# A change to a kernel

A Trainium2 kernel in Tile for eight cores. Each change is traced through the code before it is run; then its result is given, and at the end why.

## The inputs

From the reference program:

~~~python
kernel_name = 'mk_adaln_d1_jaxref_r2_9c056e'
~~~

The reference program's inputs, by name, type and shape, before any split over the cores:

~~~text
L0_attn_x: bfloat16 [8, 1024, 512]
L0_attn_wq: bfloat16 [4, 512, 128]
L0_attn_wk: bfloat16 [4, 512, 128]
L0_attn_wv: bfloat16 [4, 512, 128]
L0_attn_wo: bfloat16 [512, 512]
L0_ffn_W1: bfloat16 [512, 2048]
L0_ffn_b1: bfloat16 [2048]
L0_ffn_W2: bfloat16 [2048, 512]
L0_ffn_b2: bfloat16 [512]
L0_c: bfloat16 [8, 512]
L0_wmod: bfloat16 [512, 3072]
~~~

## The kernel

This version passes the check below.

~~~python
import numpy as np
import ml_dtypes
from concourse import bass, mybir
from concourse.libnrt import (
    PhysicalAddress,
    get_dma_mask_from_physical,
    logical_to_physical_core_id,
)
AF = mybir.ActivationFunctionType
ALU = mybir.AluOpType
AX = mybir.AxisListType
BF = mybir.dt.bfloat16
F32 = mybir.dt.float32
I32 = mybir.dt.int32
P = 128
T, D, NH, DH, INTER = 1024, 512, 4, 128, 2048
RC_LO, RC_HI = 1e-25, 1e20
NT = T // P
ALL = ("core_a", "core_b", "hbm")
POOL = mybir.EngineType.Pool
PE = mybir.EngineType.PE
ACT = mybir.EngineType.Activation
DVE = mybir.EngineType.DVE
SP = mybir.EngineType.SP
def input_shard_spec():
    return {"L0_attn_x": (ALL, None, None), "L0_c": (ALL, None)}
def _rope_tables():
    half = 32
    dims = np.arange(half, dtype=np.float32)
    freqs = np.power(np.float32(10000.0), -dims / np.float32(half)).astype(np.float32)
    rad = np.arange(T, dtype=np.float32)[None, :] * freqs[:, None]
    tab = np.stack([np.cos(rad), np.sin(rad)], axis=1)
    tab = np.tile(tab, (4, 1, 1))
    return np.ascontiguousarray(tab.astype(ml_dtypes.bfloat16))
def kernel(tc, ins, outs):
    nc = tc.nc
    x_in, c_in = ins["L0_attn_x"], ins["L0_c"]
    out = outs[0]
    tab_dram = nc.inline_tensor(_rope_tables(), name="rope_tab")
    per = tc.sbuf_pool(name="per", bufs=1)
    psum = tc.psum_pool(name="psum", bufs=1)
    with per as per, psum as psum:
        def pt(shape, dt, tag, bufs, name=None):
            return psum.tile(shape, dt, tag=tag, bufs=bufs, name=name or tag)
        def mm_tile():
            return pt([P, 512], F32, "mm", 3)
        x_sb = per.tile([P, NT, D], BF, name="x_sb")
        wo_sb = per.tile([P, NH, D], BF, name="wo_sb")
        w1_sb = per.tile([P, 4, INTER], BF, name="w1_sb")
        w2_sb = per.tile([P, 16, D], BF, name="w2_sb")
        b1_raw = per.tile([P, 16], BF, name="b1_raw")
        b1_sb = per.tile([P, 16], F32, name="b1_sb")
        b2_sb = per.tile([P, D], BF, name="b2_sb")
        ident = per.tile([P, P], BF, name="ident")
        ones = per.tile([P, P], BF, name="ones")
        modc = per.tile([P, 24], F32, name="modc")
        gaB = per.tile([P, D], BF, name="gaB")
        gbB = per.tile([P, D], BF, name="gbB")
        b2g = per.tile([P, D], F32, name="b2g")
        x1 = per.tile([P, NT, D], F32, name="x1")
        oT = per.tile([P, NH, T], BF, name="oT")
        out_sb = per.tile([P, NT, D], BF, name="out_sb")
        early = tc.sbuf_pool(name="early", bufs=1)
        with early as early:
            w_raw = early.tile([P, 2, NH, 4, DH], BF, tag="PT", bufs=2, name="w_raw")
            wk_raw, wq_raw = w_raw[:, 0], w_raw[:, 1]
            wv_raw = early.tile([P, NH, 4, DH], BF, name="wv_raw")
            wmod = [per.tile([P, 4, D], BF, tag="hT", bufs=2, name="wmod0"), early.tile([P, 4, D], BF, tag="PT", bufs=2, name="wmod1")]
            c_sb = early.tile([P, 4], BF, name="c_sb")
            tab = early.tile([P, 2, T], BF, name="tab")
            xv = x_in[0].rearrange("(t p) d -> p t d", p=P)
            wmv = ins["L0_wmod"].rearrange("(p k) n -> p k n", k=4)
            def load_w(raw, nm, eng):
                eng.dma_start(out=raw, in_=ins[nm].rearrange("h (p k) e -> p h k e", k=4))
            nc.sync.dma_start(out=x_sb[:, 0:1, :], in_=xv[:, 0:1, :])
            nc.sync.dma_start(out=c_sb[:], in_=c_in[0].rearrange("(p k) -> p k", k=4))
            nc.sync.dma_start(out=x_sb[:, 1:2, :], in_=xv[:, 1:2, :])
            nc.sync.dma_start(out=x_sb[:, 2:4, :], in_=xv[:, 2:4, :])
            nc.sync.dma_start(out=wmod[0][:], in_=wmv[:, :, 0:D])
            nc.sync.dma_start(out=wmod[1][:], in_=wmv[:, :, D : 2 * D])
            load_w(wv_raw[:], "L0_attn_wv", nc.sync)
            load_w(wk_raw, "L0_attn_wk", nc.sync)
            nc.sync.dma_start(out=tab[:, :, 0:512], in_=tab_dram[:, :, 0:512])
            nc.sync.dma_start(out=x_sb[:, 4:8, :], in_=xv[:, 4:8, :])
            load_w(wq_raw, "L0_attn_wq", nc.sync)
            nc.sync.dma_start(out=tab[:, :, 512:1024], in_=tab_dram[:, :, 512:1024])
            wmod2 = per.tile([P, 4, 4 * D], BF, tag="hT", bufs=2, name="wmod2")
            nc.sync.dma_start(out=wmod2[:], in_=wmv[:, :, 2 * D : 6 * D])
            nc.sync.dma_start(out=wo_sb[:], in_=ins["L0_attn_wo"].rearrange("(h p) n -> p h n", p=P))
            nc.sync.dma_start(out=b1_raw[:], in_=ins["L0_ffn_b1"].rearrange("(p m) -> p m", m=16))
            nc.sync.dma_start(out=b2_sb[:], in_=ins["L0_ffn_b2"][:].unsqueeze(0).broadcast_to([P, D]))
            nc.sync.dma_start(out=w1_sb[:], in_=ins["L0_ffn_W1"].rearrange("(k p) n -> p k n", p=P))
            nc.sync.dma_start(out=w2_sb[:], in_=ins["L0_ffn_W2"].rearrange("(p m) n -> p m n", m=16))
            nc.gpsimd.memset(ones[:], 1.0)
            nc.gpsimd.affine_select(
                out=ident[:], in_=ones[:], pattern=[[1, P]], compare_op=ALU.is_equal,
                fill=0.0, base=0, channel_multiplier=-1,
            )
            warm = per.tile([P, 512], BF, name="warm")
            nc.gpsimd.memset(warm[:], 1.0)
            eps = early.tile([P, 1], F32, name="eps")
            nc.vector.memset(eps[:], 1e-5)
            junk = early.tile([P, 2], F32, name="junk")
            def warm_up(n):
                mp = mm_tile()
                for _ in range(n):
                    nc.tensor.matmul(mp[:], lhsT=warm[:, 0:P], rhs=warm[:], start=True, stop=True)
            sc = early.tile([P, 4], F32, name="sc")
            sc2 = early.tile([P, 4, 2], BF, name="sc2")
            def silu_c():
                nc.gpsimd.tensor_scalar(out=sc[:], in0=sc[:], scalar1=1.0, scalar2=None, op0=ALU.add)
                nc.vector.reciprocal(out=sc[:], in_=sc[:])
                nc.gpsimd.tensor_tensor(out=sc[:], in0=c_sb[:], in1=sc[:], op=ALU.mult)
                nc.gpsimd.tensor_copy(out=sc2[:, :, 0], in_=sc[:])
                nc.gpsimd.tensor_tensor(out=sc2[:, :, 1], in0=sc[:], in1=sc2[:, :, 0], op=ALU.subtract)
            def mod_cols(mp, src, col0, strided, b0, nblk):
                for b in range(b0, b0 + nblk):
                    for k in range(4):
                        if strided:
                            lhsT = src[:, k, b % 4 : b % 4 + 4 * (P - 1) + 1 : 4]
                        else:
                            lhsT = src[:, k, col0 + b * P : col0 + (b + 1) * P]
                        nc.tensor.matmul(
                            mp[:, 2 * b : 2 * b + 2], lhsT=lhsT, rhs=sc2[:, k, :],
                            start=k == 0, stop=k == 3,
                        )
            def mod_reduce(mp, dst0, nblk):
                nc.vector.tensor_reduce(
                    out=modc[:, dst0 : dst0 + nblk],
                    in_=mp[:, 0 : 2 * nblk].rearrange("p (b two) -> p b two", two=2),
                    axis=AX.X, op=ALU.add,
                )
            def newton(var, v, y, a):
                nc.vector.tensor_scalar(out=v, in0=var, scalar1=1e-5, scalar2=None, op0=ALU.add)
                nc.vector.tensor_scalar(
                    out=y.bitcast(I32), in0=v.bitcast(I32), scalar1=1, scalar2=None, op0=ALU.logical_shift_right)
                nc.vector.tensor_scalar(
                    out=y.bitcast(I32), in0=y.bitcast(I32), scalar1=-1.0, scalar2=float(0x5F3759DF),
                    op0=ALU.mult, op1=ALU.add,
                )
                for _ in range(2):
                    nc.vector.tensor_tensor(out=a, in0=y, in1=y, op=ALU.mult)
                    nc.vector.tensor_tensor(out=a, in0=a, in1=v, op=ALU.mult)
                    nc.vector.tensor_scalar(out=a, in0=a, scalar1=-0.5, scalar2=1.5, op0=ALU.mult, op1=ALU.add)
                    nc.vector.tensor_tensor(out=y, in0=y, in1=a, op=ALU.mult)
            def ln_stats(pool, src_fn, n, tag):
                mv = pool.tile([P, n, 2], F32, tag=tag + "mv", bufs=2, name=tag + "mv")
                for i in range(n):
                    st = pool.tile([P, 6], F32, tag=tag + "st", bufs=4, name=tag + "st")
                    nc.vector.bn_stats(out=st[:], in_=src_fn(i))
                    nc.vector.bn_aggr(out=mv[:, i, :], in_=st[:])
                v = pool.tile([P, n], F32, tag=tag + "v", bufs=2, name=tag + "v")
                y = pool.tile([P, n], F32, tag=tag + "y", bufs=2, name=tag + "y")
                a = pool.tile([P, n], F32, tag=tag + "a", bufs=2, name=tag + "a")
                newton(mv[:, :, 1], v[:], y[:], a[:])
                return mv, y
            def ln_apply(dst, src, mv, y, i):
                nc.vector.tensor_scalar(
                    out=dst, in0=src, scalar1=mv[:, i, 0:1], scalar2=y[:, i : i + 1],
                    op0=ALU.subtract, op1=ALU.mult,
                )
            xnT = per.tile([P, 4, T], BF, tag="xh", bufs=1, name="xnT")
            QT = early.tile([P, NH, T], BF, name="QT")
            KT = early.tile([P, NH, T], BF, name="KT")
            V = early.tile([P, NT, NH, DH + 2], BF, name="V")
            nc.gpsimd.memset(V[:, :, :, DH : DH + 1], 1.0)
            xns1 = {}
            mv1 = early.tile([P, NT, 2], F32, name="mv1")
            sd1 = early.tile([P, NT], F32, name="sd1")
            rs1 = early.tile([P, NT], F32, name="rs1")
            nb1 = early.tile([P, NT], F32, name="nb1")
            for g in range(2):
                xns1[g] = [per.tile([P, D], BF, tag="xn2", bufs=4, name="xn") for _ in range(4)]
            st1 = {}
            def ln1_bn(t):
                st1[t] = early.tile([P, 6], F32, tag="l1st", bufs=4, name="l1st")
                nc.vector.bn_stats(out=st1[t][:], in_=x_sb[:, t, :])
            def ln1_ag(t):
                nc.vector.bn_aggr(out=mv1[:, t, :], in_=st1[t][:])
            def ln1_sd(t0, t1):
                nc.scalar.activation(sd1[:, t0:t1], mv1[:, t0:t1, 1], AF.Sqrt, bias=eps[:, 0:1])
            def ln1_rs(t0, t1):
                nc.vector.reciprocal(out=rs1[:, t0:t1], in_=sd1[:, t0:t1])
            def ln1_apply(t, by_act):
                dst = xns1[t // 4][t % 4][:]
                if by_act:
                    nc.scalar.activation(
                        dst, x_sb[:, t, :], AF.Identity, bias=nb1[:, t : t + 1], scale=rs1[:, t : t + 1])
                else:
                    nc.vector.tensor_scalar(
                        out=dst, in0=x_sb[:, t, :], scalar1=mv1[:, t, 0:1], scalar2=rs1[:, t : t + 1],
                        op0=ALU.subtract, op1=ALU.mult,
                    )
            def ln1_tps():
                return [pt([P, 2, 512], BF, "tr", 1), pt([P, 2, 512], BF, "s", 2)]
            def ln1_transpose(g, tps, order=(0, 1, 2, 3)):
                for i in order:
                    for k in range(4):
                        nc.tensor.transpose(
                            tps[k // 2][:, k % 2, i * P : (i + 1) * P], xns1[g][i][:, k : k + 4 * (P - 1) + 1 : 4],
                            ident[:],
                        )
            def ln1_evac(g, tps, parts=1):
                w = 512 // parts
                for part in range(parts):
                    for kk in range(2):
                        for k2 in range(2):
                            k = kk * 2 + k2
                            c0 = part * w
                            dst = xnT[:, k, g * 512 + c0 : g * 512 + c0 + w]
                            src = tps[kk][:, k2, c0 : c0 + w]
                            if kk == 0:
                                nc.vector.tensor_scalar(
                                    out=dst, in0=src, scalar1=modc[:, 4 + k : 5 + k], scalar2=modc[:, k : k + 1],
                                    op0=ALU.mult, op1=ALU.add,
                                )
                            else:
                                nc.scalar.activation(
                                    dst, src, AF.Identity, bias=modc[:, k : k + 1], scale=modc[:, 4 + k : 5 + k])
            wk_s = early.tile([P, 4, 4, P], BF, name="wk_s")
            wq_s = early.tile([P, 4, 4, P], BF, name="wq_s")
            def reorder(dst, raw, eng):
                for s in range(2):
                    eng.tensor_copy(
                        out=dst[:, :, s, :].rearrange("p k (h e) -> p k h e", h=NH),
                        in_=raw[:, :, :, s * 32 : s * 32 + 32].rearrange("p h k e -> p k h e"),
                    )
                for s in range(2):
                    eng.tensor_copy(
                        out=dst[:, :, 2 + s, :].rearrange("p k (h e) -> p k h e", h=2),
                        in_=raw[:, 2 * s : 2 * s + 2, :, 64:128].rearrange("p h k e -> p k h e"),
                    )
            def rope(dst, eo, g):
                gs = slice(g * 512, (g + 1) * 512)
                e, o = eo
                cs, sn = tab[:, 0, gs], tab[:, 1, gs]
                pr = [early.tile([P, 512], BF, tag="pr%d" % j, bufs=2, name="pr") for j in range(4)]
                nc.vector.tensor_tensor(out=pr[0][:], in0=e[:], in1=cs, op=ALU.mult)
                nc.vector.tensor_tensor(out=pr[1][:], in0=o[:], in1=sn, op=ALU.mult)
                nc.gpsimd.tensor_tensor(out=pr[2][:], in0=e[:], in1=sn, op=ALU.mult)
                nc.gpsimd.tensor_tensor(out=pr[3][:], in0=o[:], in1=cs, op=ALU.mult)
                for r, (a, b, op) in enumerate(((0, 1, ALU.subtract), (2, 3, ALU.add))):
                    for h in range(NH):
                        hs = slice(32 * h, 32 * h + 32)
                        nc.vector.tensor_tensor(
                            out=dst[32 * r : 32 * r + 32, h, gs], in0=pr[a][hs, :], in1=pr[b][hs, :], op=op)
            def qk_units(dst, w, g):
                gs = slice(g * 512, (g + 1) * 512)
                eo = []
                for s in range(4):
                    mp = mm_tile()
                    for k in range(4):
                        nc.tensor.matmul(mp[:], lhsT=w[:, k, s, :], rhs=xnT[:, k, gs], start=k == 0, stop=k == 3)
                    if s < 2:
                        t = early.tile([P, 512], BF, tag="eo%d" % s, bufs=2, name="eo")
                        nc.scalar.copy(t[:], mp[:])
                        eo.append(t)
                    else:
                        for h2 in range(2):
                            nc.scalar.copy(dst[64:128, 2 * (s - 2) + h2, gs], mp[64 * h2 : 64 * h2 + 64, :])
                    yield
                    if s == 1:
                        rope(dst, eo, g)
            def v_units(g):
                for t in range(4 * g, 4 * g + 4):
                    mp = mm_tile()
                    for k in range(4):
                        nc.tensor.matmul(
                            mp[:].rearrange("p (h e) -> p h e", h=NH), lhsT=xnT[:, k, t * P : (t + 1) * P],
                            rhs=wv_raw[:, :, k, :], start=k == 0, stop=k == 3,
                        )
                    nc.scalar.copy(V[:, t, :, 0:DH], mp[:].rearrange("p (h e) -> p h e", h=NH))
                    yield
            o_tiles = {}
            PTs = {}
            rcs = early.tile([P, 2 * NT * NH // 2], F32, name="rcs")
            okt = early.tile([P, NT * NH], F32, name="okt")
            okm = early.tile([P, 1], F32, name="okm")
            okb = early.tile([P, 1], BF, name="okb")
            flag = early.tile([1, 1], I32, name="flag")
            def safe_flag():
                nc.vector.tensor_scalar(out=okt[:], in0=rcs[:], scalar1=RC_LO, scalar2=None, op0=ALU.is_ge)
                nc.vector.scalar_tensor_tensor(
                    out=okt[:], in0=rcs[:], scalar=RC_HI, in1=okt[:], op0=ALU.is_le, op1=ALU.mult)
                nc.vector.tensor_reduce(out=okm[:], in_=okt[:], axis=AX.X, op=ALU.min)
                nc.vector.tensor_copy(out=okb[:], in_=okm[:])
                op = pt([P, 2, DH + 2], F32, "o", 2)
                nc.tensor.matmul(op[0:1, 0, 0:1], lhsT=okb[:], rhs=ones[:, 0:1], start=True, stop=True)
                nc.vector.tensor_scalar(
                    out=flag[:], in0=op[0:1, 0, 0:1], scalar1=P - 0.5, scalar2=None, op0=ALU.is_lt)
            def attn_true_max(g):
                for h in range(NH):
                    for ii in range(4):
                        t = 4 * g + ii
                        n = (t + 1) * P
                        sb = early.tile([P, T], F32, tag="PT", bufs=2, name="sb")
                        pb = early.tile([P, 2, T], BF, tag="PT", bufs=2, name="pb")
                        for c0 in range(0, n, 512):
                            w = min(512, n - c0)
                            mp = mm_tile()
                            nc.tensor.matmul(
                                mp[:, 0:w], lhsT=QT[:, h, t * P : n], rhs=KT[:, h, c0 : c0 + w], start=True, stop=True)
                            nc.scalar.copy(sb[:, c0 : c0 + w], mp[:, 0:w])
                        nc.gpsimd.affine_select(
                            out=sb[:, t * P : n], in_=sb[:, t * P : n], pattern=[[-1, P]],
                            compare_op=ALU.is_ge, fill=-1e30 * DH, base=0, channel_multiplier=1,
                        )
                        mx = early.tile([P, 1], F32, tag="mx", bufs=2, name="mx")
                        nc.vector.reduce_max(out=mx[:], in_=sb[:, 0:n], axis=AX.X)
                        nc.vector.tensor_scalar(out=mx[:], in0=mx[:], scalar1=-1.0 / DH, scalar2=None, op0=ALU.mult)
                        nc.scalar.activation(pb[:, 0, 0:n], sb[:, 0:n], AF.Exp, scale=1.0 / DH, bias=mx[:, 0:1])
                        tp = pt([P, NT, P], BF, "tr", 1)
                        for j in range(t + 1):
                            nc.tensor.transpose(tp[:, j, :], pb[:, 0, j * P : (j + 1) * P], ident[:])
                        nc.vector.tensor_copy(
                            out=pb[:, 1, 0:n], in_=tp[:, 0 : t + 1, :].rearrange("p j q -> p (j q)"))
                        op = pt([P, 2, DH + 2], F32, "o", 2)
                        for j in range(t + 1):
                            nc.tensor.matmul(
                                op[:, 0, 0 : DH + 1], lhsT=pb[:, 1, j * P : (j + 1) * P], rhs=V[:, j, h, 0 : DH + 1],
                                start=j == 0, stop=j == t,
                            )
                        rc = early.tile([P, 1], F32, tag="rc", bufs=2, name="rc")
                        nc.vector.reciprocal(out=rc[:], in_=op[:, 0, DH : DH + 1])
                        nc.vector.tensor_scalar(
                            out=o_tiles[g][:, ii, h * DH : (h + 1) * DH], in0=op[:, 0, 0:DH], scalar1=rc[:, 0:1],
                            scalar2=None, op0=ALU.mult,
                        )
            def attn_s(g, h, after=None):
                PT = early.tile([P, NT, 512], BF, tag="PT", bufs=2, name="PT")
                PTs[g, h] = PT
                for j in range(4 * g + 4):
                    i0 = max(j * P, g * 512)
                    lo = i0 - g * 512
                    sp = pt([P, 512], F32, "s", 2)
                    nc.tensor.matmul(
                        sp[:, lo:512], lhsT=KT[:, h, j * P : (j + 1) * P], rhs=QT[:, h, i0 : (g + 1) * 512],
                        start=True, stop=True,
                    )
                    nc.scalar.activation(PT[:, j, lo:512], sp[:, lo:512], AF.Exp, scale=1.0 / DH)
                    if j >= 4 * g:
                        nc.gpsimd.affine_select(
                            out=PT[:, j, lo : lo + P], in_=PT[:, j, lo : lo + P], pattern=[[1, P]],
                            compare_op=ALU.is_ge, fill=0.0, base=0, channel_multiplier=-1,
                        )
                    if after is not None and j == 4 * g + 3:
                        after(h)
                    yield
            def attn_pv(g, h):
                PT = PTs[g, h]
                for ip in range(2):
                    op = pt([P, 2, DH + 2], F32, "o", 2)
                    for i2 in range(2):
                        ii = ip * 2 + i2
                        n = 4 * g + ii + 1
                        for j in range(n):
                            nc.tensor.matmul(
                                op[:, i2, 0 : DH + 1], lhsT=PT[:, j, ii * P : (ii + 1) * P], rhs=V[:, j, h, 0 : DH + 1],
                                start=j == 0, stop=j == n - 1,
                            )
                            if g == 1 and j == 3:
                                yield
                        if i2 == 0:
                            yield
                    c = 4 * (2 * g + ip) + h
                    rc = rcs[:, 2 * c : 2 * c + 2].unsqueeze(2)
                    nc.vector.reciprocal(out=rc, in_=op[:, :, DH : DH + 1])
                    nc.vector.tensor_tensor(
                        out=o_tiles[g][:, 2 * ip : 2 * ip + 2, h * DH : (h + 1) * DH], in0=op[:, :, 0:DH],
                        in1=rc.broadcast_to([P, 2, DH]), op=ALU.mult,
                    )
                    yield
            def attn_out_units(g):
                for i in range(5):
                    if i < 4:
                        t = 4 * g + i
                        tp = pt([P, NH, P], BF, "tr", 1)
                        for h in range(NH):
                            nc.tensor.transpose(tp[:, h, :], o_tiles[g][:, i, h * DH : (h + 1) * DH], ident[:])
                        if g == 0:
                            nc.vector.tensor_copy(out=oT[:, :, t * P : (t + 1) * P], in_=tp[:])
                        else:
                            nc.scalar.copy(oT[:, :, t * P : (t + 1) * P], tp[:])
                        yield
                    if i > 0:
                        t = 4 * g + i - 1
                        mp = mm_tile()
                        for h in range(NH):
                            nc.tensor.matmul(
                                mp[:], lhsT=oT[:, h, t * P : (t + 1) * P], rhs=wo_sb[:, h, :],
                                start=h == 0, stop=h == NH - 1,
                            )
                        nc.vector.tensor_tensor(out=x1[:, t, :], in0=mp[:], in1=x_sb[:, t, :], op=ALU.add)
                        yield
            xns2 = {}
            def ln2_norm(g):
                mv, y = ln_stats(per, lambda i: x1[:, g * 4 + i, :], 4, "l2")
                xns2[g] = []
                for i in range(4):
                    xn = per.tile([P, D], BF, tag="xn2", bufs=4, name="xn2")
                    ln_apply(xn[:], x1[:, g * 4 + i, :], mv, y, i)
                    xns2[g].append(xn)
            def ln2_units(g):
                for kk in range(2):
                    tp = pt([P, 2, 512], BF, "tr", 1)
                    for k2 in range(2):
                        k = kk * 2 + k2
                        for i in range(4):
                            nc.tensor.transpose(
                                tp[:, k2, i * P : (i + 1) * P], xns2[g][i][:, k * P : (k + 1) * P], ident[:])
                    for k2 in range(2):
                        k = kk * 2 + k2
                        nc.vector.tensor_scalar(
                            out=h2T[:, k, g * 512 : (g + 1) * 512], in0=tp[:, k2, :], scalar1=modc[:, 16 + k : 17 + k],
                            scalar2=modc[:, 12 + k : 13 + k], op0=ALU.mult, op1=ALU.add,
                        )
                    yield
            hTs = {}
            def ffn1_units(g):
                if g not in hTs:
                    hTs[g] = per.tile([P, 16, 512], BF, tag="hT", bufs=2, name="hT")
                hT = hTs[g]
                for m in range(16):
                    mp = mm_tile()
                    for k in range(4):
                        nc.tensor.matmul(
                            mp[:], lhsT=w1_sb[:, k, m : m + 16 * (P - 1) + 1 : 16], rhs=h2T[:, k, g * 512 : (g + 1) * 512],
                            start=k == 0, stop=k == 3,
                        )
                    if m % 2 == 0 and (g == 1 or m >= 6):
                        nc.scalar.activation(hT[:, m, :], mp[:], AF.Relu, bias=b1_sb[:, m : m + 1])
                    else:
                        nc.vector.tensor_scalar(
                            out=hT[:, m, :], in0=mp[:], scalar1=b1_sb[:, m : m + 1], scalar2=0.0, op0=ALU.add, op1=ALU.max
                        )
                    yield
            def ffn2_units(t, c0, c1):
                hT = hTs[t // 4]
                i = t % 4
                mp = mm_tile()
                for m in range(16):
                    nc.tensor.matmul(
                        mp[:, 0 : c1 - c0], lhsT=hT[:, m, i * P : (i + 1) * P], rhs=w2_sb[:, m, c0:c1],
                        start=m == 0, stop=m == 15,
                    )
                    if m % 4 == 3 and m < 15:
                        yield
                nc.vector.tensor_tensor(
                    out=out_sb[:, t, c0:c1], in0=mp[:, 0 : c1 - c0], in1=x1[:, t, c0:c1], op=ALU.add)
                yield
            def gate_prep(col0, nm):
                g = early.tile([P, 4], F32, tag="gt", bufs=2, name="gt")
                m = early.tile([P, 4], F32, tag="gm", bufs=2, name="gm")
                src = modc[:, col0 : col0 + 4]
                nc.vector.scalar_tensor_tensor(out=m[:], in0=src, scalar=-1.0, in1=src, op0=ALU.mult, op1=ALU.max)
                nc.vector.tensor_scalar(out=m[:], in0=m[:], scalar1=0.25, scalar2=None, op0=ALU.max)
                nc.vector.tensor_scalar(out=g[:], in0=src, scalar1=0.0, scalar2=2.0, op0=ALU.is_ge, op1=ALU.mult)
                nc.vector.scalar_tensor_tensor(out=g[:], in0=g[:], scalar=-1.0, in1=m[:], op0=ALU.add, op1=ALU.mult)
                dg = early.tile([P, 4, P], BF, tag="dg", bufs=2, name="dg")
                for kk in range(4):
                    nc.vector.tensor_scalar(
                        out=dg[:, kk, :], in0=ident[:], scalar1=g[:, kk : kk + 1], scalar2=None, op0=ALU.mult)
                return dg
            def gate_unit(dg, dst):
                mp = mm_tile()
                nc.tensor.matmul(
                    mp[:], lhsT=ones[:], rhs=dg[:].rearrange("p k e -> p (k e)"), start=True, stop=True)
                nc.scalar.copy(dst[:], mp[:])
                yield
            def run(*gens):
                for g in gens:
                    for _ in g:
                        pass
            def chain(*gens):
                for g in gens:
                    yield from g
            def merge(main, fill, ratio):
                acc = 0.0
                for _ in main:
                    acc += ratio
                    while acc >= 1.0:
                        next(fill, None)
                        acc -= 1.0
            def attn_units(g, after=None):
                prev = None
                for h in range(NH):
                    pv = attn_pv(g, prev) if prev is not None else iter(())
                    for _ in attn_s(g, h, after):
                        next(pv, None)
                        yield
                    for _ in pv:
                        yield
                    prev = h
                yield from attn_pv(g, prev)
            def w2_scale(m, eng):
                eng.tensor_tensor(out=w2_sb[:, m, :], in0=w2_sb[:, m, :], in1=gbB[:], op=ALU.mult)
            def add_b2g(t):
                nc.gpsimd.tensor_tensor(out=x1[:, t, :], in0=x1[:, t, :], in1=b2g[:], op=ALU.add)
            h2T = per.tile([P, 4, T], BF, tag="xh", bufs=1, name="h2T")
            o_tiles[0] = early.tile([P, 4, D], BF, name="o0")
            o_tiles[1] = early.tile([P, 4, D], BF, name="o1")
            with tc.manual_schedule(engines={PE, ACT, DVE, POOL}):
                nc.scalar.activation(junk[:, 0:1], eps[:], AF.Exp)
                nc.scalar.activation(sc[:], c_sb[:], AF.Exp, scale=-1.0)
                nc.scalar.activation(junk[:, 1:2], eps[:], AF.Sqrt)
                warm_up(13)
                ln1_bn(0)
                silu_c()
                ln1_bn(1)
                ln1_ag(0)
                ln1_ag(1)
                ln1_bn(2)
                ln1_sd(0, 2)
                ln1_bn(3)
                ln1_rs(0, 2)
                ln1_ag(2)
                nc.vector.scalar_tensor_tensor(
                    out=nb1[:, 0:2], in0=mv1[:, 0:2, 0], scalar=-1.0, in1=rs1[:, 0:2], op0=ALU.mult, op1=ALU.mult)
                ln1_ag(3)
                ln1_sd(2, 4)
                ln1_apply(0, True)
                ln1_apply(1, False)
                ln1_rs(2, 4)
                ln1_apply(2, False)
                ln1_apply(3, False)
                mp = mm_tile()
                tps = ln1_tps()
                mod_cols(mp, wmod[0], 0, True, 0, 4)
                ln1_transpose(0, tps, (1, 0))
                mod_cols(mp, wmod[1], 0, True, 4, 4)
                ln1_transpose(0, tps, (2, 3))
                warm_up(2)
                nc.scalar.activation(junk[:, 0:1], junk[:, 0:1], AF.Exp)
                mod_reduce(mp, 0, 8)
                nc.vector.tensor_scalar(out=modc[:, 4:8], in0=modc[:, 4:8], scalar1=1.0, scalar2=None, op0=ALU.add)
                ln1_evac(0, tps, 2)
                reorder(wk_s, wk_raw, nc.vector)
                run(v_units(0))
                for t in range(4, 8):
                    ln1_bn(t)
                for t in range(4, 8):
                    ln1_ag(t)
            with tc.manual_schedule(engines={PE, POOL}):
                reorder(wq_s, wq_raw, nc.gpsimd)
                newton(mv1[:, 4:8, 1], sd1[:, 4:8], rs1[:, 4:8], nb1[:, 4:8])
                for t in range(4, 8):
                    ln1_apply(t, False)
                run(qk_units(KT, wk_s, 0))
                q0 = qk_units(QT, wq_s, 0)
                next(q0)
                next(q0)
                tps = ln1_tps()
                ln1_transpose(1, tps)
                ln1_evac(1, tps)
                run(q0)
                mp = mm_tile()
                mod_cols(mp, wmod2, 0, False, 0, 16)
                k1 = qk_units(KT, wk_s, 1)
                next(k1)
                next(k1)
                dgs = {}
                def prep_units():
                    mod_reduce(mp, 8, 16)
                    nc.vector.tensor_scalar(
                        out=modc[:, 16:20], in0=modc[:, 16:20], scalar1=1.0, scalar2=None, op0=ALU.add)
                    dga = gate_prep(8, "ga")
                    dgb = gate_prep(20, "gb")
                    yield from gate_unit(dga, gaB)
                    yield from gate_unit(dgb, gbB)
                kq1 = chain(k1, qk_units(QT, wq_s, 1), prep_units(), v_units(1))
                merge(attn_units(0), kq1, 8 / 19)
                for h in range(NH):
                    nc.vector.tensor_tensor(out=wo_sb[:, h, :], in0=wo_sb[:, h, :], in1=gaB[:], op=ALU.mult)
                nc.gpsimd.tensor_copy(out=b1_sb[:], in_=b1_raw[:])
                nc.gpsimd.tensor_tensor(out=b2g[:], in0=b2_sb[:], in1=gbB[:], op=ALU.mult)
                def after(h):
                    for m in range(2 * h, 2 * h + 2):
                        w2_scale(m, nc.gpsimd)
                a1 = attn_units(1, after)
                merge(kq1, a1, 2.0)
                merge(attn_out_units(0), a1, 1.0)
                ln2_norm(0)
                for _ in range(12):
                    next(a1, None)
                merge(ln2_units(0), a1, 2.0)
                f0 = ffn1_units(0)
                merge(a1, f0, 0.5)
                next(f0)
                next(f0)
                for m in range(8, 16):
                    w2_scale(m, nc.vector)
                merge(attn_out_units(1), f0, 0.5)
                ln2_norm(1)
                for t in range(4):
                    add_b2g(t)
                next(f0)
                safe_flag()
                unsafe = nc.values_load(
                    flag[0:1, 0:1], engines=[PE, ACT, DVE, POOL], min_val=0, max_val=1,
                    skip_runtime_bounds_check_because="the flag is the result of a comparison, 0 or 1",
                )
                run(f0)
                run(ffn2_units(0, 0, D))
                f21 = ffn2_units(1, 0, D)
                merge(ln2_units(1), f21, 2.0)
                run(f21)
                for t in range(4, NT):
                    add_b2g(t)
            with tc.If(unsafe != 0, preferred_fallthrough_block=False):
                for g in range(2):
                    attn_true_max(g)
                    run(attn_out_units(g))
                    ln2_norm(g)
                    run(ln2_units(g))
                    for t in range(4 * g, 4 * g + 4):
                        add_b2g(t)
                    if g == 0:
                        run(ffn1_units(0))
                        run(ffn2_units(0, 0, D))
                        run(ffn2_units(1, 0, D))
        late = tc.sbuf_pool(name="late", bufs=1)
        with late as late:
            gath = late.tile([P, NT, 7, D], BF, name="gath")
            chunks = [(t, 0, 512) for t in range(7)] + [(7, 0, 256), (7, 256, 512)]
            with tc.collective(
                replica_groups=[list(range(8))], shared_outs=[gath[:]], sems=len(chunks)
            ) as cc:
                ov = out.rearrange("b (t p) d -> p t b d", p=P)
                n_arr = sum(
                    bin(get_dma_mask_from_physical(
                        logical_to_physical_core_id(r, 0, trn_type="TRN2"),
                        logical_to_physical_core_id(0, 0, trn_type="TRN2"))).count("1")
                    for r in range(1, 8)
                )
                def send(ci):
                    t, c0, c1 = chunks[ci]
                    for arm in tc.SwitchCoreId([POOL, SP], n=256):
                        lg = arm.logical
                        r = lg % 8
                        if r == 0:
                            nc.sync.dma_start(out=ov[:, t, 0, c0:c1], in_=out_sb[:, t, c0:c1])
                            if ci == 0:
                                cc.wait_entry_barrier(synchronizes=[])
                            cc.wait_inc(cc.sems[ci], n_arr, acquire=[gath[:, t, :, c0:c1]])
                            nc.sync.dma_start(out=ov[:, t, 1:8, c0:c1], in_=gath[:, t, :, c0:c1])
                        else:
                            dst_ph = logical_to_physical_core_id(lg - r, arm.node_id_4, trn_type="TRN2")
                            pa = PhysicalAddress.from_phys(dst_ph)
                            cc.remote_dma(
                                gath[:, t, r - 1, c0:c1], out_sb[:, t, c0:c1], remote_sem=cc.sems[ci],
                                pid=pa.pnc, routing_id=pa.rid,
                                dma_engine_mask=get_dma_mask_from_physical(arm.pa.phys, dst_ph),
                            )
                with tc.manual_schedule(engines={PE}):
                    run(ffn1_units(1))
                    run(ffn2_units(2, 0, D))
                for ci in range(2):
                    send(ci)
                for ci in range(2, len(chunks)):
                    if ci > 2:
                        with tc.manual_schedule(engines={PE}):
                            run(ffn2_units(*chunks[ci]))
                    send(ci)
~~~

## The check

Each version is built for the chip and then run in the instruction-level simulator with its race detector on. The run must end, and the outputs must be finite and agree with the reference within bounds. A version can fail by a data race, a semaphore race, a deadlock, NaN or inf, wrong values, a read of memory that it has not written, or a refusal by the build. The simulator fills memory that was never written with NaN and refuses most reads of bytes that still belong to an earlier tile. Tile gives a tile its slot at its first write; tiles of one tag take their slots in the order in which the code first writes them, while other ready work may be reordered; a deadlock over slots is found when the kernel is built.

## Change 1, to the kernel above

~~~diff
--- before.py
+++ after.py
@@ -288,44 +288,86 @@
                 nc.tensor.matmul(op[0:1, 0, 0:1], lhsT=okb[:], rhs=ones[:, 0:1], start=True, stop=True)
                 nc.vector.tensor_scalar(
                     out=flag[:], in0=op[0:1, 0, 0:1], scalar1=P - 0.5, scalar2=None, op0=ALU.is_lt)
-            def attn_true_max(g):
-                for h in range(NH):
-                    for ii in range(4):
-                        t = 4 * g + ii
-                        n = (t + 1) * P
-                        sb = early.tile([P, T], F32, tag="PT", bufs=2, name="sb")
-                        pb = early.tile([P, 2, T], BF, tag="PT", bufs=2, name="pb")
-                        for c0 in range(0, n, 512):
-                            w = min(512, n - c0)
-                            mp = mm_tile()
+            def redo_with_true_max(mp_f21):
+                fa = early.tile([P, 2, T], F32, tag="PT", bufs=2, name="fa")
+                fb = early.tile([P, 2, T], BF, tag="PT", bufs=2, name="fb")
+                sb, rel, pb, pbT = fa[:, 0, :], fa[:, 1, :], fb[:, 0, :], fb[:, 1, :]
+                sm = early.tile([P, 12], F32, name="sm")
+                row0, mx, rc, y, v, a = (sm[:, i : i + 1] for i in range(6))
+                st, mv = sm[:, 6:12], early.tile([P, 2], F32, name="smv")
+                o = o_tiles[0][:, 0, :]
+                oTt = oT[:, :, 0:P]
+                nc.gpsimd.iota(rel, pattern=[[1, T]], base=0, channel_multiplier=-1, allow_small_or_imprecise_dtypes=True)
+                nc.vector.memset(row0, 0.0)
+                with tc.For_i(0, NT, 1) as t:
+                    ts = bass.ds(t * P, P)
+                    t1 = bass.ds(t, 1)
+                    with tc.For_i(0, NH, 1) as h:
+                        h1 = bass.ds(h, 1)
+                        nc.vector.tensor_scalar(
+                            out=sb, in0=rel, scalar1=row0, scalar2=-1e30 * DH, op0=ALU.is_gt, op1=ALU.mult)
+                        for c in range(2):
+                            cs = slice(c * 512, (c + 1) * 512)
+                            mp = pt([P, 512], F32, "s", 2)
                             nc.tensor.matmul(
-                                mp[:, 0:w], lhsT=QT[:, h, t * P : n], rhs=KT[:, h, c0 : c0 + w], start=True, stop=True)
-                            nc.scalar.copy(sb[:, c0 : c0 + w], mp[:, 0:w])
-                        nc.gpsimd.affine_select(
-                            out=sb[:, t * P : n], in_=sb[:, t * P : n], pattern=[[-1, P]],
-                            compare_op=ALU.is_ge, fill=-1e30 * DH, base=0, channel_multiplier=1,
-                        )
-                        mx = early.tile([P, 1], F32, tag="mx", bufs=2, name="mx")
-                        nc.vector.reduce_max(out=mx[:], in_=sb[:, 0:n], axis=AX.X)
-                        nc.vector.tensor_scalar(out=mx[:], in0=mx[:], scalar1=-1.0 / DH, scalar2=None, op0=ALU.mult)
-                        nc.scalar.activation(pb[:, 0, 0:n], sb[:, 0:n], AF.Exp, scale=1.0 / DH, bias=mx[:, 0:1])
+                                mp[:].unsqueeze(1), lhsT=QT[:, h1, ts].rearrange("p a q -> p (a q)"), rhs=KT[:, h1, cs],
+                                start=True, stop=True)
+                            nc.vector.tensor_tensor(out=sb[:, cs], in0=sb[:, cs], in1=mp[:], op=ALU.add)
+                        nc.vector.reduce_max(out=mx, in_=sb, axis=AX.X)
+                        nc.vector.tensor_scalar(out=mx, in0=mx, scalar1=-1.0 / DH, scalar2=None, op0=ALU.mult)
+                        nc.scalar.activation(pb, sb, AF.Exp, scale=1.0 / DH, bias=mx)
                         tp = pt([P, NT, P], BF, "tr", 1)
-                        for j in range(t + 1):
-                            nc.tensor.transpose(tp[:, j, :], pb[:, 0, j * P : (j + 1) * P], ident[:])
-                        nc.vector.tensor_copy(
-                            out=pb[:, 1, 0:n], in_=tp[:, 0 : t + 1, :].rearrange("p j q -> p (j q)"))
+                        for j in range(NT):
+                            nc.tensor.transpose(tp[:, j, :], pb[:, j * P : (j + 1) * P], ident[:])
+                        nc.vector.tensor_copy(out=pbT, in_=tp[:].rearrange("p j q -> p (j q)"))
                         op = pt([P, 2, DH + 2], F32, "o", 2)
-                        for j in range(t + 1):
+                        for j in range(NT):
                             nc.tensor.matmul(
-                                op[:, 0, 0 : DH + 1], lhsT=pb[:, 1, j * P : (j + 1) * P], rhs=V[:, j, h, 0 : DH + 1],
-                                start=j == 0, stop=j == t,
+                                op[:, 0:1, 0 : DH + 1], lhsT=pbT[:, j * P : (j + 1) * P], rhs=V[:, j, h1, 0 : DH + 1],
+                                start=j == 0, stop=j == NT - 1,
                             )
-                        rc = early.tile([P, 1], F32, tag="rc", bufs=2, name="rc")
-                        nc.vector.reciprocal(out=rc[:], in_=op[:, 0, DH : DH + 1])
+                        nc.vector.reciprocal(out=rc, in_=op[:, 0, DH : DH + 1])
                         nc.vector.tensor_scalar(
-                            out=o_tiles[g][:, ii, h * DH : (h + 1) * DH], in0=op[:, 0, 0:DH], scalar1=rc[:, 0:1],
-                            scalar2=None, op0=ALU.mult,
-                        )
+                            out=o[:, bass.ds(h * DH, DH)], in0=op[:, 0, 0:DH], scalar1=rc, scalar2=None, op0=ALU.mult)
+                    nc.vector.tensor_scalar(out=row0, in0=row0, scalar1=float(P), scalar2=None, op0=ALU.add)
+                    tp = pt([P, NH, P], BF, "tr", 1)
+                    for h in range(NH):
+                        nc.tensor.transpose(tp[:, h, :], o[:, h * DH : (h + 1) * DH], ident[:])
+                    nc.vector.tensor_copy(out=oTt, in_=tp[:])
+                    mp = pt([P, 512], F32, "s", 2)
+                    for h in range(NH):
+                        nc.tensor.matmul(mp[:], lhsT=oTt[:, h, :], rhs=wo_sb[:, h, :], start=h == 0, stop=h == NH - 1)
+                    x1t = fa[:, 0, 0:D]
+                    nc.vector.tensor_tensor(
+                        out=x1t.unsqueeze(1), in0=mp[:].unsqueeze(1), in1=x_sb[:, t1, :], op=ALU.add)
+                    nc.vector.bn_stats(out=st, in_=x1t)
+                    nc.vector.bn_aggr(out=mv[:], in_=st)
+                    newton(mv[:, 1:2], v, y, a)
+                    nc.vector.tensor_scalar(
+                        out=o, in0=x1t, scalar1=mv[:, 0:1], scalar2=y, op0=ALU.subtract, op1=ALU.mult)
+                    tp = pt([P, NH, P], BF, "tr", 1)
+                    for k in range(4):
+                        nc.tensor.transpose(tp[:, k, :], o[:, k * P : (k + 1) * P], ident[:])
+                    for k in range(4):
+                        nc.vector.tensor_scalar(
+                            out=h2T[:, k, ts], in0=tp[:, k, :], scalar1=modc[:, 16 + k : 17 + k],
+                            scalar2=modc[:, 12 + k : 13 + k], op0=ALU.mult, op1=ALU.add,
+                        )
+                    nc.vector.tensor_tensor(
+                        out=x1[:, t1, :], in0=x1t.unsqueeze(1), in1=b2g[:].unsqueeze(1), op=ALU.add)
+                hT = hTs[0]
+                with tc.For_i(0, 16, 1) as m:
+                    mp = pt([P, 512], F32, "s", 2)
+                    for k in range(4):
+                        nc.tensor.matmul(
+                            mp[:], lhsT=w1_sb[:, k, bass.ds(m, P, 16)], rhs=h2T[:, k, 0:512], start=k == 0, stop=k == 3)
+                    nc.vector.tensor_scalar(
+                        out=hT[:, bass.ds(m, 1), :], in0=mp[:].unsqueeze(1), scalar1=b1_sb[:, bass.ds(m, 1)], scalar2=0.0,
+                        op0=ALU.add, op1=ALU.max)
+                run(ffn2_units(0, 0, D))
+                for m in range(8):
+                    nc.tensor.matmul(
+                        mp_f21[:], lhsT=hT[:, m, P : 2 * P], rhs=w2_sb[:, m, :], start=m == 0, stop=False)
             def attn_s(g, h, after=None):
                 PT = early.tile([P, NT, 512], BF, tag="PT", bufs=2, name="PT")
                 PTs[g, h] = PT
@@ -434,10 +476,12 @@
                             out=hT[:, m, :], in0=mp[:], scalar1=b1_sb[:, m : m + 1], scalar2=0.0, op0=ALU.add, op1=ALU.max
                         )
                     yield
+            f2_psum = {}
             def ffn2_units(t, c0, c1):
                 hT = hTs[t // 4]
                 i = t % 4
                 mp = mm_tile()
+                f2_psum[t] = mp
                 for m in range(16):
                     nc.tensor.matmul(
                         mp[:, 0 : c1 - c0], lhsT=hT[:, m, i * P : (i + 1) * P], rhs=w2_sb[:, m, c0:c1],
@@ -596,28 +640,17 @@
                 next(f0)
                 safe_flag()
                 unsafe = nc.values_load(
-                    flag[0:1, 0:1], engines=[PE, ACT, DVE, POOL], min_val=0, max_val=1,
+                    flag[0:1, 0:1], min_val=0, max_val=1,
                     skip_runtime_bounds_check_because="the flag is the result of a comparison, 0 or 1",
                 )
                 run(f0)
                 run(ffn2_units(0, 0, D))
                 f21 = ffn2_units(1, 0, D)
-                merge(ln2_units(1), f21, 2.0)
-                run(f21)
+                merge(ln2_units(1), f21, 1.0)
                 for t in range(4, NT):
                     add_b2g(t)
             with tc.If(unsafe != 0, preferred_fallthrough_block=False):
-                for g in range(2):
-                    attn_true_max(g)
-                    run(attn_out_units(g))
-                    ln2_norm(g)
-                    run(ln2_units(g))
-                    for t in range(4 * g, 4 * g + 4):
-                        add_b2g(t)
-                    if g == 0:
-                        run(ffn1_units(0))
-                        run(ffn2_units(0, 0, D))
-                        run(ffn2_units(1, 0, D))
+                redo_with_true_max(f2_psum[1])
         late = tc.sbuf_pool(name="late", bufs=1)
         with late as late:
             gath = late.tile([P, NT, 7, D], BF, name="gath")
@@ -652,6 +685,7 @@
                                 dma_engine_mask=get_dma_mask_from_physical(arm.pa.phys, dst_ph),
                             )
                 with tc.manual_schedule(engines={PE}):
+                    run(f21)
                     run(ffn1_units(1))
                     run(ffn2_units(2, 0, D))
                 for ci in range(2):
~~~

### Trace

1. Hunks in order.
 (a) `attn_true_max` gives way to `redo_with_true_max(mp_f21)`. This touches tags PT, s, tr, o and mm, plus `sm`, `smv`, `o_tiles[0]`, `oT`, `h2T`, `x1` and `hTs[0]`, mostly inside runtime `For_i` loops; mm only after them.
 (b) `f2_psum[t] = mp` records the PSUM tile of an `ffn2_units` call.
 (c) `values_load` loses its engine list.
 (d) The merge ratio goes from 2.0 to 1.0 and `run(f21)` is removed there.
 (e) The `If` body becomes one call.
 (f) `run(f21)` moves to the head of the PE section in the late block.

2. How far does f21 get before the `If`? `ln2_units(1)` yields twice, at kk=0 and kk=1. With ratio 1.0 `merge` does one `next(f21)` per yield. `ffn2_units` yields at `m % 4 == 3 and m < 15`. The first `next` therefore issues m=0..3 and the second m=4..7. Eight matmuls are in the bank, with start at m=0. The later `run(f21)` issues m=8..15 with start only at `m == 0`, so it accumulates. The repair's `for m in range(8)` also covers m=0..7, with start at m=0. The counts agree: 8 + 8 = 16 on either path.

3. Is `f2_psum[1]` set when it is read? `f2_psum[t] = mp` runs at the first `next(f21)`, in the merge before the `If`. The argument is evaluated at the call. The inner `ffn2_units(0, 0, D)` sets only key 0. The right tile is passed.

4. Restarting an open group. On a chip, on the unsafe path the m=0 matmul with start clears the bank's written bits over all 128 partitions and overwrites 512 columns; m=1..7 add. The Trainium skill's PSUM page says a start clears the whole bank for the quadrants written, so a second group starting in that bank would spoil the first. Here the first partial sum is meant to be discarded, and nothing else lives in that bank. After the `If`, m=8..15 find their bits set and add. On the safe path the original partial sum stands.

5. PSUM space and slots. mm 3, tr 1, s 2 and o 2 make 8 banks. `tp` is 8*128*2 = 2048 B, exactly one bank. `mp` is 2048 B, and `op` 2*130*4 = 1040 B. While f21 holds one mm slot, two remain. The repair takes one mm tile, for t=0. Its other products use s or, for PV, o; in s the two c trips fit two slots. In the late section f21 runs first in PE order and its add releases the third slot, so `ffn1_units(1)` is not stuck behind it. No cycle over slots appears.

6. What does f21 read late, after `early` is closed? It reads `hTs[0]`, `w2_sb` and `x1` and writes `out_sb`, all from `per`. `gath` may lie over early bytes, but f21 touches none of them. Is the hT slot taken by `hTs[1]`? The order of first writes for the tag is wmod0, wmod2, hT0, hT1, so with two slots hT1 follows wmod2. wmod2 was last read by `mod_cols(mp, wmod2, ...)`, long before. hT0 stays intact.

7. Does `send(1)` leave before chunk 1 is written? The add of f21 is coded before `send(1)`, so Tile orders the DMA's read of `out_sb[:, 1]` after it. `x1[:, 1]` already carries b2g through `add_b2g(t)` for t<4, or through the repair's final add. It is added once on each path.

8. SBUF. `fa` is 2*1024*4 = 8192 B, the same as PT's 8*512*2; `fb` is 4096 B. Two tiles use two PT slots, whose former tiles (g=1, h=2 and 3) were last read by `attn_pv` before the `If`. `sm` (48 B) and `smv` (8 B) replace two tags of two slots, so the pool does not grow.

9. Loop trips of the repair. `rel` = column − partition and `row0` = 0, 128, …, 896. The test `rel > row0` is column > row, so the fill −1.28e32 falls on the future only. At t=0, h=0 `sb` is written in full by the mask, then each c half gets its scores, with one PSUM input and one SBUF input. The max, exp, eight transposes and eight PV matmuls use all 1024 keys; masked ones give exp = 0. At t=3 `row0` is 384, and at t=7, h=3 `ts` ends at 1024. `sb` is reused as `x1t` after its last head and rewritten next trip; `rel` sits in the other half and survives.

10. First writes inside a loop: `fb` at the exp, `smv` at `bn_aggr`. Each trip writes before it reads: `pb` before the transposes, `pbT` before PV, `mv` before `newton`. `row0` and `rel` are set before the loop. `o`, `oT`, `h2T` and `hT` were all written earlier.

11. Operands. `mp[:].unsqueeze(1)` is [128,1,512] against `KT[:, h1, cs]` at [128,1,512]; `op[:, 0:1, 0:129]` matches `V[:, j, h1, 0:129]`; `hT[:, ds(m,1), :]` matches `mp[:].unsqueeze(1)`. `bass.ds(m, P, 16)` with m=15 ends at 15 + 16*127 = 2031 + 16 = 2047, inside 2048. How the builder bounds a stepped dynamic slice is not visible, and nothing printed refutes it. GpSimd's iota goes to SBUF. VectorE writes SBUF throughout, with at most one PSUM tensor input. PE writes fp32, or bf16 for transposes.

12. Registers and control. `For_i` has an all-engine barrier at its back edge, so SP must enter the `If` as well. Dropping the engine list supplies `unsafe` to every engine if the default means all, which fits the removed argument being a restriction. SP's loads precede it, and its sends come after the `If`. No producer of `flag` waits on those sends.

13. Old values against the new. WAR on `hT` between f21's m=0..7 and the rewrite is tracked through the tile. In the repair `ffn2_units(0)` reads the rewritten `hT`, `x1` and scaled `w2_sb`. `ffn1_units(1)` later reads the rewritten `h2T` for g=1, which the t loop covers through t=7.

14. Forecast. No certain fault was met. The riskiest new access is the accumulation held open in f21's bank over the `If`. What remains is a builder refusal over a dynamic slice or a loop within the `If`. A pass is expected.

Verdict before the run: it passes the check (chance of passing: 78 in 100).

### Result

The version passed the check.

## Why change 1 passed

A near version deadlocked:

~~~text
concourse.bass_interp.DeadlockException: Deadlock detected!
Tile mm_1456 (needed by I-1431, BassTileLoopBlock from kernel.py::302) is waiting for a slot of tag 'mm' (without tag= or offset=, a tile's tag is its name) of pool 'psum' (bufs=3); only 1 of that tag's slots is held (by mm_1399), but this control-flow block can't start until as many are free as its body uses.
If the tiles on a line above must be live at the same time, raise bufs= for their tag or give some of them another tag.
Core 0, ins I-1523, BassTileLoopBlock from kernel.py::359 deadlocked waiting for instruction I-1520, InstTensorScalarPtr from kernel.py::352 to complete in instruction I-1523
[cut]
~~~

From that version to this one:

~~~diff
--- before.py
+++ after.py
@@ -309,5 +309,5 @@
                         for c in range(2):
                             cs = slice(c * 512, (c + 1) * 512)
-                            mp = mm_tile()
+                            mp = pt([P, 512], F32, "s", 2)
                             nc.tensor.matmul(
                                 mp[:].unsqueeze(1), lhsT=QT[:, h1, ts].rearrange("p a q -> p (a q)"), rhs=KT[:, h1, cs],
@@ -335,5 +335,5 @@
                         nc.tensor.transpose(tp[:, h, :], o[:, h * DH : (h + 1) * DH], ident[:])
                     nc.vector.tensor_copy(out=oTt, in_=tp[:])
-                    mp = mm_tile()
+                    mp = pt([P, 512], F32, "s", 2)
                     for h in range(NH):
                         nc.tensor.matmul(mp[:], lhsT=oTt[:, h, :], rhs=wo_sb[:, h, :], start=h == 0, stop=h == NH - 1)
@@ -358,5 +358,5 @@
                 hT = hTs[0]
                 with tc.For_i(0, 16, 1) as m:
-                    mp = mm_tile()
+                    mp = pt([P, 512], F32, "s", 2)
                     for k in range(4):
                         nc.tensor.matmul(
~~~

The easiest place to break is the slot held across the `If`. With `merge(ln2_units(1), f21, 1.0)` the generator f21 stops after eight matmuls, and `run(f21)` comes only in the late PE section. Its tile of tag mm (bufs 3) therefore stays live through the repair and cannot be released before it, so two mm slots are free.

The near version's message gives the deciding rule: a control-flow block "can't start until as many are free as its body uses". There, the body of the `t` loop used mm three times: twice in `for c in range(2)` and once for the output projection. Three were needed and two were free. The message names the holder only as mm_1399; by the printed code, f21's tile is the only mm tile still in use at that point. The loop could not start, and I-1523, the later `m` loop, waited for I-1520, likely the `h2T` write in that first loop.

The passing version writes `mp = pt([P, 512], F32, "s", 2)` at both places, and in the `m` loop as well. Neither loop body then uses an mm slot. The body of the `t` loop now takes s three times, but that tag has only two slots. The users of tag s printed before the `If` are finished with their tiles, so both can be freed, and the pass shows that this is enough. Inside the `If`, mm is taken once, by `ffn2_units(0, 0, D)`, and two are free.

On a chip. No chip run of this version is shown, and a pass in the simulator leaves that open.

The trace in hindsight. Step 5 came nearest: it counted one held mm slot, two remaining, and the loop products on s or o. It did not state that a loop of the repair must find all the mm slots that its body uses free before starting, and step 14 ranked the open accumulation as the riskiest place instead. So the outcome was right, with the decisive rule missing.

Step 12 rested on a guess about the default of `values_load`, and step 11 on an unseen bound check of `bass.ds(m, P, 16)`; the pass shows that the build accepts both. Whether the check's inputs make `unsafe` nonzero is not printed, so the repair's arithmetic is not settled by this result.

To carry over. When a change leaves a PSUM tile live across an `If` or runtime loop that does not use it, count the slots of its tag that the body uses against those still free, because, as the message puts it, the block can't start until as many are free as its body uses.
